# A change to a kernel

A Trainium2 kernel in Tile for eight cores. Each change is traced through the code before it is run; then its result is given, and at the end why.

## The inputs

From the reference program:

~~~python
kernel_name = 'mk_vit_tower_d1_tok_img768_r4_3629e8'
~~~

The reference program's inputs, by name, type and shape, before any split over the cores:

~~~text
x: bfloat16 [8, 3, 128, 128]
L0_tok_W: bfloat16 [192, 768]
L0_tok_b: bfloat16 [192]
L0_attn_Wq: bfloat16 [192, 192]
L0_attn_bq: bfloat16 [192]
L0_attn_Wk: bfloat16 [192, 192]
L0_attn_bk: bfloat16 [192]
L0_attn_Wv: bfloat16 [192, 192]
L0_attn_bv: bfloat16 [192]
L0_attn_Wo: bfloat16 [192, 192]
L0_attn_bo: bfloat16 [192]
L0_ffn_gate_w: bfloat16 [32, 192]
L0_ffn_W1: bfloat16 [32, 192, 512]
L0_ffn_b1: bfloat16 [32, 512]
L0_ffn_W2: bfloat16 [32, 512, 512]
L0_ffn_b2: bfloat16 [32, 512]
L0_ffn_W3: bfloat16 [32, 512, 64]
L0_ffn_b3: bfloat16 [32, 64]
L0_ffn_Wl: bfloat16 [32, 64, 192]
L0_ffn_bl: bfloat16 [32, 192]
~~~

## The kernel

This version passes the check below.

~~~python
import numpy as np
import ml_dtypes
from concourse import mybir
import concourse.bass as bass
BF = mybir.dt.bfloat16
F16 = mybir.dt.float16
F32 = mybir.dt.float32
I32 = mybir.dt.int32
U32 = mybir.dt.uint32
ALU = mybir.AluOpType
ACTF = mybir.ActivationFunctionType
AX = mybir.AxisListType
CORES = ("core_a", "core_b", "hbm")
CAP = 72
NE = 4
ORDER = (3, 2, 1, 0)
PAIR = 128
NPASS = 8
WARM0 = 5
WARM1 = 4
def input_shard_spec():
    ex = lambda n: (CORES,) + (None,) * (n - 1)
    return {
        "x": ex(4),
        "L0_ffn_W1": ex(3), "L0_ffn_b1": ex(2),
        "L0_ffn_W2": ex(3), "L0_ffn_b2": ex(2),
        "L0_ffn_W3": ex(3), "L0_ffn_b3": ex(2),
        "L0_ffn_Wl": ex(3), "L0_ffn_bl": ex(2),
    }
def _consts():
    bf = ml_dtypes.bfloat16
    f16 = np.float16
    parts = {}
    parts["identh"] = np.eye(128).astype(f16)
    ang = np.arange(64)[:, None] / 10000.0 ** (np.arange(0, 16, 2) / 16.0)[None, :]
    cos = np.tile(np.concatenate([np.cos(ang)] * 2, 1), (1, 12))
    sin = np.tile(np.concatenate([-np.sin(ang), np.sin(ang)], 1), (1, 12))
    parts["cos"] = np.concatenate([cos * -0.25, cos], 0).astype(f16)
    parts["sin"] = np.concatenate([sin * -0.25, sin], 0).astype(f16)
    m = np.where(np.arange(64)[None, :] > np.arange(64)[:, None], 1e30, 0.0)
    parts["cmask"] = np.concatenate([m, m], 0).astype(bf)
    d = np.arange(128)
    parts["hmask"] = np.stack([(d // 16) % 2 == 0, (d // 16) % 2 == 1], 1).astype(f16)
    early = list(parts)
    p = np.arange(128)
    sel = (p[:, None, None] % 16 == np.arange(64)[None, None, :] % 16) & (np.arange(4)[None, :, None] == np.arange(64)[None, None, :] // 16)
    parts["sel"] = sel.reshape(128, 256).astype(bf)
    parts["tri"] = (np.arange(128)[:, None] <= np.arange(128)[None, :]).astype(bf)
    it = np.stack([np.arange(1, CAP + 1), np.arange(CAP, 0, -1)] * (NE // 2), 1)
    parts["iota"] = np.broadcast_to(it.reshape(1, -1), (128, CAP * NE)).astype(f16)
    ind = np.zeros((128, 4, CAP))
    for k in range(4):
        ind[k, k, :] = 1
    parts["ind"] = ind.reshape(128, -1).astype(bf)
    parts["thr"] = np.broadcast_to((np.arange(1, NPASS) * CAP)[None, :], (128, NPASS - 1)).astype(f16)
    parts["one"] = np.ones((128, NPASS - 1), f16)
    blobs, where = [[], []], {}
    for k, v in parts.items():
        b = 0 if k in early else 1
        where[k] = (b, sum(a.shape[1] for a in blobs[b]), v.shape[1], F16 if v.dtype == f16 else BF)
        blobs[b].append(np.ascontiguousarray(v).view(np.uint16))
    return [np.concatenate(b, 1).view(bf) for b in blobs], where
def kernel(tc, ins, outs):
    nc = tc.nc
    out = outs[0]
    G8 = [list(range(8))]
    V, A, T, P, SY = nc.vector, nc.scalar, nc.tensor, nc.gpsimd, nc.sync
    pid = nc.partition_id()
    blobs, where = _consts()
    blob_d = [nc.inline_tensor(b, name=f"cblob{i}") for i, b in enumerate(blobs)]
    idf_d = nc.inline_tensor(np.eye(32, dtype=np.float32), name="cidf")
    with tc.sbuf_pool(name="sb", bufs=1) as sb, tc.psum_pool(name="ps", bufs=1) as pp:
        def tile(shape, dt, name):
            return sb.tile(shape, dt, name=name)
        def ptile(shape, dt, name):
            return pp.tile(shape, dt, name=name, tag="r", bufs=6)
        x = ins["x"]
        xq = tile([48, 64, 16], BF, "xq")
        wt = tile([96, 2, 768], BF, "wt")
        cb = [tile([128, b.shape[1]], BF, f"cb{i}") for i, b in enumerate(blobs)]
        A.preload_act_table_set("natural_log_exp_and_others")
        SY.dma_start(out=wt[:], in_=ins["L0_tok_W"].rearrange("(t p) f -> p t f", p=96))
        wz = tile([128, 512], BF, "wz")
        V.memset(wz[:], 0.0)
        onesb = tile([128, 128], BF, "onesb")
        V.memset(onesb[:], 1.0)
        identb_t = tile([128, 128], BF, "identb_t")
        P.affine_select(out=identb_t[:], in_=onesb[:], pattern=[[-1, 128]], compare_op=ALU.is_equal, fill=0.0, base=0, channel_multiplier=1)
        for i, eng in ((0, SY), (1, A), (2, SY), (3, A), (4, A), (5, P)):
            n, c = divmod(i, 3)
            eng.dma_start(out=xq[i * 8:(i + 1) * 8], in_=x[0, c, n * 64:(n + 1) * 64, :].rearrange("h (w q) -> w h q", w=8))
        wa = tile([96, 4, 2, 192], BF, "wa")
        wa_d = lambda eng, i: eng.dma_start(out=wa[:, i], in_=ins["L0_attn_" + ("Wq", "Wk", "Wv", "Wo")[i]].rearrange("(p t) f -> p t f", t=2))
        wa_d(SY, 0)
        gw = tile([32, 192], BF, "gw")
        wa_d(SY, 1)
        SY.dma_start(out=gw[:], in_=ins["L0_ffn_gate_w"][:, :])
        wa_d(SY, 2)
        rows = tile([128, 2, 192], BF, "rows")
        V.memset(rows[:], 0.0)
        tb = tile([96, 2, 2], BF, "tb")
        tb16 = tile([96, 2, 2], F16, "tb16")
        with nc.allow_non_contiguous_dma(reason="384 bias elements"):
            P.dma_start(out=tb[:, 0, :], in_=ins["L0_tok_b"].rearrange("(t p) -> p t", p=96))
            P.dma_start(out=rows[0:1, 0, :], in_=ins["L0_tok_b"].rearrange("(o d) -> o d", o=1))
            P.dma_start(out=tb[:, 1, :], in_=ins["L0_attn_bv"].rearrange("(t p) -> p t", p=96))
        P.dma_start(out=cb[0][:], in_=blob_d[0][:, :])
        wa_d(SY, 3)
        idf = tile([32, 32], F32, "idf")
        P.tensor_copy(tb16[:, 1, :], tb[:, 1, :])
        wo32 = tile([96, 2, 192], F32, "wo32")
        P.tensor_copy(wo32[:], wa[:, 3])
        def C(name):
            b, o, n, dt = where[name]
            ap = cb[b][:, o:o + n]
            return ap if dt == BF else ap.bitcast(dt)
        bqk = tile([128, 192], BF, "bqk")
        SY.dma_start(out=bqk[0:64, :], in_=ins["L0_attn_bq"].rearrange("(o d) -> o d", o=1).to_broadcast([64, 192]))
        SY.dma_start(out=bqk[64:128, :], in_=ins["L0_attn_bk"].rearrange("(o d) -> o d", o=1).to_broadcast([64, 192]))
        vblk = tile([128, 2, 3, 2, 16], F16, "vblk")
        V.memset(vblk[:], 0.0)
        rr = tile([128, 2, 2, 3, 32], F16, "rr")
        V.memset(rr[:], 0.0)
        b2 = tile([16, 128], BF, "b2")
        b2z = tile([128, NE, 128], BF, "b2z")
        P.memset(b2z[:], 0.0)
        w1 = tile([97, NE, 2, 512], BF, "w1")
        w2 = tile([128, NE, 4, 512], BF, "w2")
        w3 = tile([128, NE * 4 + 1, 64], BF, "w3")
        P.memset(w3[:, NE * 4, :], 0.0)
        b3 = tile([64, NE], BF, "b3")
        wl = tile([65, NE, 192], BF, "wl")
        b3p = tile([128, 2], BF, "b3p")
        wlp = tile([128, 2, 192], BF, "wlp")
        blz = tile([128, 2, 192], BF, "blz")
        P.memset(blz[:], 0.0)
        own = tile([128, 2, PAIR], BF, "own")
        P.memset(own[:], 0.0)
        w2_d = lambda eng, e0, n: eng.dma_start(out=w2[:, e0:e0 + n], in_=ins["L0_ffn_W2"][e0:e0 + n].rearrange("e (k p) f -> p e k f", p=128))
        SY.dma_start(out=rows[0:1, 1, :], in_=ins["L0_attn_bo"].rearrange("(o d) -> o d", o=1))
        SY.dma_start(out=idf[:], in_=idf_d[:, :])
        SY.dma_start(out=w1[0:96], in_=ins["L0_ffn_W1"].rearrange("e (t p) f -> p e t f", p=96))
        SY.dma_start(out=w1[96:97, :, 1, :], in_=ins["L0_ffn_b1"].rearrange("(o e) f -> o e f", o=1))
        SY.dma_start(out=b2z[0:4], in_=ins["L0_ffn_b2"].rearrange("e (m p) -> m e p", m=4))
        SY.dma_start(out=b2[:], in_=ins["L0_ffn_b2"].rearrange("e (m p) -> (e m) p", m=4))
        SY.dma_start(out=w3[:, 0:NE * 4, :], in_=ins["L0_ffn_W3"].rearrange("e (k p) f -> p (e k) f", p=128))
        SY.dma_start(out=wlp[:], in_=ins["L0_ffn_Wl"].rearrange("(g t) p f -> (t p) g f", t=2))
        with nc.allow_non_contiguous_dma(reason="256 bias elements"):
            SY.dma_start(out=b3p[:], in_=ins["L0_ffn_b3"].rearrange("(g t) p -> (t p) g", t=2))
        SY.dma_start(out=cb[1][:], in_=blob_d[1][:, :])
        for w in range(2):
            SY.dma_start(out=blz[w * 64:w * 64 + 1, :, :], in_=ins["L0_ffn_bl"].rearrange("(g o) f -> o g f", o=2)[w:w + 1])
        w2_d(SY, 2, 2)
        ones = onesb
        cneg = tile([96, 96], F16, "cneg")
        V.memset(cneg[:], -1.0 / 192.0)
        idw = tile([96, 194], BF, "idw")
        V.memset(idw[:, 96:98], -1.0)
        eps = tile([128, 1], F32, "eps")
        V.memset(eps[:], 1e-5)
        xe = tile([97, 2, NE, CAP], BF, "xe")
        P.memset(xe[96:97, 1], 1.0)
        zp = [tile([128, PAIR], BF, f"zp{i}") for i in range(2)]
        for i in range(2):
            P.memset(zp[i][:], 0.0)
        SW = tile([128, 4, 2, PAIR], BF, "SW")
        if 2 * CAP < PAIR:
            P.memset(SW[:], 0.0)
        def warm(n, w=512):
            wps = ptile([128, 512], F32, "wps")
            for _ in range(n):
                T.matmul(wps[:, 0:w], lhsT=wz[:, 0:128], rhs=wz[:, 0:w], start=True, stop=True)
        identb, identh = identb_t[:], C("identh")
        h_ps = pp.tile([128, 192], F32, name="h_ps")
        aux_ps = pp.tile([128, 512], F32, name="aux_ps")
        hT_ps = aux_ps[0:96, 0:128].rearrange("p (t n) -> p t n", t=2)
        EN = mybir.EngineType
        man = lambda: tc.manual_schedule(engines={EN.PE, EN.Activation, EN.DVE})
        with man():
            warm(WARM0)
            warm(1, 256)
            V.tensor_copy(idw[:, 0:96], identb[0:96, 0:96])
            V.tensor_copy(idw[:, 98:194], identb[0:96, 0:96])
            wT = tile([128, 6, 192], F16, "wT")
            nws = tile([128, 6], F32, "nws")
            wTc = tile([128, 6, 192], F16, "wTc")
            center = lambda j: V.tensor_scalar(out=wTc[:, j, :], in0=wT[:, j, :], scalar1=nws[:, j:j + 1], scalar2=None, op0=ALU.add)
            wtv = wt[:].rearrange("p t (h q c) -> p t h q c", h=2, c=3)
            jorder = (0, 2, 4, 1, 3, 5)
            for g, n in ((0, 2), (2, 2), (4, 1), (5, 1)):
                wT_ps = ptile([128, n, 194], F32, "wT_ps")
                for jj in range(n):
                    j = jorder[g + jj]
                    for t in range(2):
                        T.matmul(wT_ps[:, jj, t * 96:t * 96 + 97], lhsT=wtv[:, t, j % 2, :, j // 2], rhs=idw[:, t * 97:t * 97 + 97],
                                 start=(t == 0 and jj == 0), stop=(t == 1), skip_group_check=True)
                src = wT_ps[:].rearrange("p j (t d) -> p j t d", t=2)[:, :, :, 0:96]
                dst = wT[:, g:g + n, :].rearrange("p j (t d) -> p j t d", t=2)
                if g in (0, 4):
                    V.tensor_copy(dst, src)
                    V.tensor_scalar(out=nws[:, g:g + n], in0=wT_ps[:, :, 96], scalar1=1.0 / 192.0, scalar2=None, op0=ALU.mult)
                else:
                    A.copy(dst, src)
                    A.activation(nws[:, g:g + n], wT_ps[:, :, 96], ACTF.Copy, scale=1.0 / 192.0)
            for j in (0, 1):
                center(j)
            A.activation(wTc[:, 2, :], wT[:, 2, :], ACTF.Identity, bias=nws[:, 2:3])
            warm(1, 384)
            xT_ps = [ptile([128, 4, 2, 24], BF, "xT_ps") for _ in range(2)]
            for hf in range(2):
                for i in range(4):
                    T.transpose(xT_ps[hf][:, i].rearrange("p n c -> p (n c)"), xq[:, i * 16 + hf * 8:i * 16 + hf * 8 + 8, :].rearrange("p a b -> p (a b)"), identb[0:48, 0:48])
            xT = tile([128, 2, 3, 2, 2, 4, 8], F16, "xT")
            for hf in range(2):
                for n in range(2):
                    src = xT_ps[hf][:, :, n, :].rearrange("p i (c w) -> p c i w", c=3).unsqueeze(2).to_broadcast([128, 3, 2, 4, 8])
                    (A.copy if hf else V.tensor_copy)(xT[:, hf, :, :, n], src)
            for j in (4, 3, 5):
                center(j)
            A.copy(tb16[:, 0, :], tb[:, 0, :])
            xTd = lambda p: xT[:, jorder[p] % 2, jorder[p] // 2].rearrange("p d n i w -> p (d n i w)")
            xTc = lambda p: xT[:, jorder[p] % 2, jorder[p] // 2, 0].rearrange("p n i w -> p (n i w)")
            waT = tile([96, 4, 2, 192], BF, "waT")
            def wa_t(i, eng):
                wp = ptile([96, 2, 192], BF, "wp")
                for ti in range(2):
                    for to in range(2):
                        T.transpose(wp[:, ti, to * 96:(to + 1) * 96], wa[:, i, to, ti * 96:(ti + 1) * 96], identb[0:96, 0:96])
                eng(waT[:, i].rearrange("k i (p t) -> k i t p", t=2), wp[:].rearrange("k i (t p) -> k i t p", t=2))
            wa_t(0, V.tensor_copy)
            wa_t(1, A.copy)
            def rstd(mv, np_, nm):
                lnv = tile([np_, 1], F32, nm + "ln")
                A.activation(lnv[:], mv[:, 1:2], ACTF.Ln, bias=eps[0:np_, :])
                rs = tile([np_, 1], F32, nm + "rs")
                A.activation(rs[:], lnv[:], ACTF.Exp, scale=-0.5)
                return rs
            for j in range(6):
                T.matmul(h_ps[:], lhsT=xTd(j), rhs=wT[:, j, :], start=(j == 0), stop=False, skip_group_check=True)
            T.matmul(h_ps[:], lhsT=ones[:], rhs=rows[:, 0, :], start=False, stop=False, skip_group_check=True)
            gws = tile([32, 1], F32, "gws")
            gc = tile([32, 192], F32, "gc")
            A.activation(gc[:], gw[:], ACTF.Copy, scale=-1.0 / 192.0, accum_out=gws[:])
            A.activation(gc[:], gw[:], ACTF.Identity, bias=gws[:])
            st1 = tile([128, 6], F32, "st1")
            V.bn_stats(st1[:], h_ps[:])
            mv1 = tile([128, 2], F32, "mv1")
            V.bn_aggr(mv1[:], st1[:])
            rs1 = rstd(mv1, 128, "l1")
            for t in range(2):
                for j in (0, 1, 2, 4, 3, 5):
                    T.matmul(hT_ps[:, t, :], lhsT=wTc[:, j, t * 96:t * 96 + 96], rhs=xTc(j), start=(j == 0 and t == 0), stop=False, skip_group_check=True)
                T.matmul(hT_ps[:, t, :], lhsT=rows[:, 0, t * 96:(t + 1) * 96], rhs=ones[:, 0:64], start=False, stop=False, skip_group_check=True)
            for t in range(2):
                T.matmul(hT_ps.rearrange("p t n -> p (t n)"), lhsT=cneg[:], rhs=tb16[:, 0, t:t + 1].to_broadcast([96, 128]), start=False, stop=False, skip_group_check=True)
            hT = tile([96, 2, 64], F16, "hT")
            V.tensor_copy(hT[:], hT_ps)
            bqk1 = tile([128, 1], BF, "bqk1")
            V.scalar_tensor_tensor(out=bqk1[:], in0=bqk[:, 0:1], scalar=rs1[:], in1=C("cos").bitcast(BF)[:, 0:1], op0=ALU.mult, op1=ALU.add)
            wa_t(2, A.copy)
            gT_ps = aux_ps[0:96, 128:256].rearrange("p (l t e) -> p l t e", l=2, t=2)
            g2_ps = aux_ps[0:96, 256:320].rearrange("p (t e) -> p t e", t=2)
            lg_ps = aux_ps[0:64, 320:352]
            gT = tile([96, 2, 2, 32], F32, "gT")
            g2 = tile([96, 2, 2, 32], F16, "g2")
            qk_ps = ptile([128, 192], F32, "qk_ps")
            v_ps = ptile([128, 192], F32, "v_ps")
            for dst, ii in ((qk_ps, (0, 1)), (v_ps, (2, 2))):
                for t in range(2):
                    for hf in range(2):
                        T.matmul(dst[hf * 64:hf * 64 + 64, :], lhsT=hT[:, t, :], rhs=waT[:, ii[hf], t, :], start=(t == 0), stop=(t == 1), skip_group_check=True)
            for hh in range(2):
                sl = slice(hh * 64, hh * 64 + 64)
                A.activation(vblk[sl, :, :, hh, :].rearrange("p a g e -> p (a g) e"),
                             v_ps[sl, :].rearrange("p (ag hh e) -> p ag hh e", hh=2, e=16)[:, :, hh, :], ACTF.Copy, scale=rs1[sl, :])
            for t in range(2):
                for l, src in enumerate((gc[:, t * 96:(t + 1) * 96], gc[:].rearrange("e (p t) -> e t p", t=2)[:, t])):
                    T.matmul(gT_ps[:, l, t], lhsT=src, rhs=idf[:], start=False, stop=True, skip_group_check=True)
            A.copy(gT[:], gT_ps)
            wa_t(3, A.copy)
            for hf in range(2):
                for t in range(2):
                    T.matmul(g2_ps[:, hf], lhsT=wo32[:, t, hf * 96:hf * 96 + 96], rhs=gT[:, 1, t], start=False, stop=(t == 1), skip_group_check=True)
            A.copy(g2[:, 0], g2_ps)
            warm(2)
            s_ps = [ptile([128, 2, 64], F32, "s_ps") for _ in range(3)]
            for g in range(3):
                T.matmul(s_ps[g][:], lhsT=identb, rhs=C("cmask").unsqueeze(1).to_broadcast([128, 2, 64]), start=True, stop=False, skip_group_check=True)
            tq = tile([128, 192], F16, "tq")
            V.scalar_tensor_tensor(out=tq[:], in0=qk_ps[:], scalar=rs1[:], in1=bqk[:], op0=ALU.mult, op1=ALU.add)
            u = tile([128, 192], F16, "u")
            V.tensor_tensor(out=u[:], in0=tq[:], in1=C("cos"), op=ALU.mult)
            vv = tile([128, 192], F16, "vv")
            r4 = lambda ap: ap.rearrange("p (h s e) -> p h s e", s=2, e=8)
            V.tensor_tensor(out=r4(vv[:]), in0=r4(tq[:])[:, :, ::-1, :], in1=r4(C("sin")), op=ALU.mult)
            hd = lambda ap: ap.rearrange("p (f g h e) -> p f h g e", f=2, g=3, h=2)
            V.tensor_tensor(out=rr[:, :, :, :, 0:16], in0=hd(u[:]), in1=hd(vv[:]), op=ALU.add)
            qkT = tile([96, 2, 2, 128], F16, "qkT")
            rT_ps = [ptile([96, 2, 128], F16, "rT_ps") for _ in range(2)]
            for hf in range(2):
                for hh in range(2):
                    T.transpose(rT_ps[hf][:, hh, :], rr[:, hf, hh].rearrange("p g e -> p (g e)"), identh)
                (V.tensor_copy if hf else A.copy)(qkT[:, hf], rT_ps[hf][:])
            warm(1)
            for g in range(3):
                for hf in range(2):
                    for hh in range(2):
                        r = slice(g * 32, g * 32 + 32)
                        T.matmul(s_ps[g][hf * 64:hf * 64 + 64, hh, :], lhsT=qkT[r, hf, hh, 0:64], rhs=qkT[r, hf, hh, 64:128], start=False, stop=True, skip_group_check=True)
            T.matmul(h_ps[0:64, :], lhsT=ones[:, 0:64], rhs=rows[:, 1, :], start=False, stop=False, skip_group_check=True)
            for t in range(2):
                T.matmul(h_ps[0:64, :], lhsT=tb16[:, 1, t:t + 1].to_broadcast([96, 64]), rhs=waT[:, 3, t, :], start=False, stop=False, skip_group_check=True)
            for td in range(2):
                T.matmul(hT_ps[:, td, :], lhsT=rows[:, 1, td * 96:(td + 1) * 96], rhs=ones[:, 0:64], start=False, stop=False, skip_group_check=True)
                for t in range(2):
                    T.matmul(hT_ps[:, td, :], lhsT=waT[:, 3, t, td * 96:(td + 1) * 96], rhs=tb16[:, 1, t:t + 1].to_broadcast([96, 64]), start=False, stop=False, skip_group_check=True)
            warm(1)
            h2T = tile([96, 2, 64], F32, "h2T")
            V.tensor_tensor(out=g2[:, 1], in0=g2_ps, in1=g2[:, 0], op=ALU.subtract)
            mx = tile([128, 6], F32, "mx")
            ssub = tile([128, 6, 64], F32, "ssub")
            pe = tile([128, 6, 64], F16, "pe")
            sm = tile([128, 6], F32, "sm")
            ri = tile([128, 6], F32, "ri")
            pT_ps = [ptile([128, 3 - i, 128], F16, "pT_ps") for i in (1, 2)]
            pT = tile([128, 3, 128], F16, "pT")
            o_ps = ptile([128, 96], F32, "oa_ps")
            gsl = [slice(2 * g, 2 * g + 2) for g in range(3)]
            for g in range(3):
                V.tensor_reduce(out=mx[:, gsl[g]], in_=s_ps[g][:], axis=AX.X, op=ALU.min)
            V.tensor_tensor(out=ssub[:, gsl[2], :], in0=mx[:, gsl[2]].unsqueeze(2).to_broadcast([128, 2, 64]), in1=s_ps[2][:], op=ALU.subtract)
            for g in range(3):
                if g < 2:
                    for hh in range(2):
                        A.activation(pe[:, 2 * g + hh, :], s_ps[g][:, hh, :], ACTF.Exp, scale=-1.0, bias=mx[:, 2 * g + hh:2 * g + hh + 1])
                else:
                    A.activation(pe[:, gsl[g], :], ssub[:, gsl[g], :], ACTF.Exp)
                T.transpose(pT_ps[g // 2][:, g % 2, :], pe[:, gsl[g], :].rearrange("p a b -> p (a b)"), identh)
            warm(1)
            A.copy(h2T[:], hT_ps)
            A.copy(pT[:, 0:2, :], pT_ps[0][:])
            for g in range(3):
                V.tensor_reduce(out=sm[:, gsl[g]], in_=pe[:, gsl[g], :], axis=AX.X, op=ALU.add)
            V.tensor_copy(pT[:, 2, :], pT_ps[1][:, 0, :])
            V.reciprocal(ri[:], sm[:])
            for g in range(3):
                for hf in range(2):
                    T.matmul(o_ps[hf * 64:hf * 64 + 64, g * 32:g * 32 + 32], lhsT=pT[:, g, hf * 64:hf * 64 + 64], rhs=vblk[:, hf, g].rearrange("p a e -> p (a e)"), start=True, stop=True, skip_group_check=True)
            for t in range(2):
                T.matmul(lg_ps, lhsT=h2T[:, t, :], rhs=gT[:, 0, t, :], start=False, stop=False, skip_group_check=True)
            on = tile([128, 6, 16], F16, "on")
            V.tensor_tensor(out=on[:], in0=o_ps[:].rearrange("p (h e) -> p h e", e=16), in1=ri[:].unsqueeze(2).to_broadcast([128, 6, 16]), op=ALU.mult)
            oT_ps = ptile([96, 128], F16, "oT_ps")
            warm(1)
            warm(1, 128)
            T.transpose(oT_ps[:], on[:].rearrange("p h e -> p (h e)"), identh)
            warm(1)
            oT = tile([96, 128], F16, "oT")
            A.copy(oT[:], oT_ps[:])
            for l in range(2):
                for t in range(2):
                    T.matmul(lg_ps, lhsT=oT[:, t * 64:t * 64 + 64], rhs=g2[:, l, t, :], start=False, stop=(l == 1 and t == 1), skip_group_check=True)
            for t in range(2):
                T.matmul(h_ps[0:64, :], lhsT=oT[:, t * 64:t * 64 + 64], rhs=waT[:, 3, t, :], start=False, stop=False, skip_group_check=True)
            st2 = tile([64, 6], F32, "st2")
            pm = tile([64, 32], BF, "pm")
            pay = tile([64, 224], BF, "pay")
            m8 = tile([64, 8], F32, "m8")
            lc = tile([64, 32], F32, "lc")
            mr = tile([64, 32], F32, "mr")
            V.max(m8[:], lg_ps)
            V.bn_stats(st2[:], h_ps[0:64, :])
            V.memset(m8[:, 2:8], -3e38)
            mv2 = tile([64, 2], F32, "mv2")
            V.bn_aggr(mv2[:], st2[:])
            V.match_replace(mr[:], m8[:], lg_ps, 3e38)
            rs2 = rstd(mv2, 64, "l2")
            V.tensor_scalar(out=lc[:], in0=lg_ps, scalar1=m8[:, 0:1], scalar2=None, op0=ALU.subtract)
            V.tensor_scalar(out=pm[:], in0=mr[:], scalar1=1e38, scalar2=None, op0=ALU.is_ge)
            V.tensor_scalar(out=pay[:, 0:192], in0=h_ps[0:64, :], scalar1=mv2[:, 0:1], scalar2=rs2[:], op0=ALU.subtract, op1=ALU.mult)
            A.activation(pay[:, 192:224].bitcast(F16), lc[:], ACTF.Exp, scale=rs2[:])
            A.preload_act_table_set("gelu_and_others")
            w2_d(A, ORDER[2], 1)
            w2_d(A, ORDER[3], 1)
            A.dma_start(out=wl[0:64], in_=ins["L0_ffn_Wl"].rearrange("e p f -> p e f"))
            A.dma_start(out=wl[64:65], in_=ins["L0_ffn_bl"].rearrange("(o e) f -> o e f", o=1))
            with nc.allow_non_contiguous_dma(reason="256 bias elements"):
                A.dma_start(out=b3[:], in_=ins["L0_ffn_b3"].rearrange("e p -> p e"))
            b2T_ps = ptile([128, 16], BF, "b2T_ps")
            T.transpose(b2T_ps[:], b2[:], identb[0:16, 0:16])
            b2T = tile([128, 16], F32, "b2T")
            V.tensor_copy(b2T[:], b2T_ps[:])
            warm(WARM1)
        every = tile([128, 4, 224], BF, "every")
        mask = tile([128, 4, 32], BF, "mask")
        with tc.collective(replica_groups=G8, shared_outs=[mask[:], every[:]], sems=2) as cc:
            cc.remote_dma_broadcast_einops(mask[:], pm[:], remote_sem=cc.sems[0], repeat="R (a p) f -> S (R p) a f", sizes={"a": 4})
            cc.remote_dma_broadcast_einops(every[:], pay[:], remote_sem=cc.sems[1], repeat="R (a p) f -> S (R p) a f", sizes={"a": 4})
            cc.wait_inc(cc.sems[0], 16, acquire=[mask[:]])
            cc.wait_inc(cc.sems[1], 16, acquire=[every[:]])
        em = tile([128, 4, 32], F32, "em")
        den = tile([128, 4], F32, "den")
        zz = tile([128, 4], F32, "zz")
        den2 = tile([128, 4], F32, "den2")
        rden = tile([128, 4], F32, "rden")
        key = tile([128, 4, NE], F16, "key")
        wme = tile([128, 4, NE], F16, "wme")
        S = tile([128, 4, CAP, NE], BF, "S")
        iota = C("iota").rearrange("p (s e) -> p s e", e=NE)
        ST = tile([128, 2, 4, 128], BF, "ST")
        h1 = tile([128, NE, 4, CAP], BF, "h1")
        h2 = tile([128, NE, 4, CAP], BF, "h2")
        osb = tile([128, 2, 192], BF, "osb")
        swo = tile([128, 4, 2, PAIR], BF, "swo")
        cnt = tile([128, NE], F32, "cnt")
        pairs = tile([128, 2], F32, "pairs")
        full = tile([128, 1], F32, "full")
        kept = tile([128, 1], F32, "kept")
        y = [tile([128, 2, 192], BF, f"y{i}") for i in range(2)]
        cmax = tile([128, 1], F32, "cmax")
        over = tile([128, NPASS - 1], F32, "over")
        over2 = tile([128, 1], F32, "over2")
        nover = tile([128, 1], I32, "nover")
        def gather():
            xa_ps = [ptile([96, CAP], F32, "xa_ps") for _ in range(2)]
            xb_ps = [ptile([96, CAP, NE - 1], F32, "xb_ps") for _ in range(2)]
            for a in range(4):
                for es in (slice(3, 4), slice(0, 3)) if a == 0 else (slice(0, 4),):
                    V.tensor_tensor(out=S[:, a, :, es], in0=iota[:, :, es], in1=key[:, a, es].unsqueeze(1).to_broadcast([128, CAP, es.stop - es.start]), op=ALU.is_equal)
                for t in range(2):
                    T.matmul(xa_ps[t][:], lhsT=every[:, a, t * 96:(t + 1) * 96], rhs=S[:, a, :, NE - 1], start=(a == 0), stop=(a == 3))
                for t in range(2):
                    T.matmul(xb_ps[t][:], lhsT=every[:, a, t * 96:(t + 1) * 96], rhs=S[:, a, :, 0:NE - 1], start=(a == 0), stop=(a == 3))
            exa = every[:].bitcast(F16)[:, :, 192:224]
            V.tensor_copy(cnt[:], cnt_ps[:])
            V.tensor_tensor(out=em[:], in0=exa, in1=mask[:], op=ALU.mult)
            V.tensor_reduce(out=zz[:], in_=exa, axis=AX.X, op=ALU.add)
            A.copy(xe[0:96, 0, NE - 1], xa_ps[0][:])
            V.tensor_copy(xe[0:96, 1, NE - 1], xa_ps[1][:])
            for es in (slice(2, 3), slice(0, 2)):
                for t, op in enumerate((A.copy, V.tensor_copy)):
                    op(xe[0:96, t, es], xb_ps[t][:].rearrange("p s e -> p e s")[:, es])
            V.tensor_reduce(out=den[:], in_=em[:], axis=AX.X, op=ALU.add)
        def weights(_):
            V.scalar_tensor_tensor(out=den2[:], in0=zz[:], scalar=1e-20, in1=den[:], op0=ALU.mult, op1=ALU.add)
            V.reciprocal(rden[:], den2[:])
            V.tensor_tensor(out=wme[:], in0=em[:, :, bass.ds(pid * NE, NE)], in1=rden[:].unsqueeze(2).to_broadcast([128, 4, NE]), op=ALU.mult)
            ov, up = 2 * CAP - PAIR, PAIR - CAP
            Sg = S[:].rearrange("p a s (g w) -> p a w g s", w=2)
            wg = wme[:].rearrange("p a (g w) -> p a w g", w=2)
            lo = max(ov, 0)
            for a in range(4):
                P.tensor_tensor(out=SW[:, a, :, up + lo:], in0=Sg[:, a, 1, :, lo:], in1=wg[:, a, 1].unsqueeze(2).to_broadcast([128, 2, CAP - lo]), op=ALU.mult)
            V.tensor_tensor(out=SW[:, :, :, 0:CAP], in0=Sg[:, :, 0], in1=wg[:, :, 0].unsqueeze(3).to_broadcast([128, 4, 2, CAP]), op=ALU.mult)
            if ov > 0:
                P.tensor_tensor(out=swo[:, :, :, 0:ov], in0=Sg[:, :, 1, :, 0:ov], in1=wg[:, :, 1].unsqueeze(3).to_broadcast([128, 4, 2, ov]), op=ALU.mult)
            for w in range(2):
                r = slice(w * 64, w * 64 + 64)
                V.tensor_tensor(out=own[r, :, w * up:w * up + CAP], in0=iota[r, :, w].unsqueeze(1).to_broadcast([64, 2, CAP]),
                                in1=cnt[r].rearrange("p (g w) -> p g w", w=2)[:, :, w].unsqueeze(2).to_broadcast([64, 2, CAP]), op=ALU.is_le)
            V.tensor_copy(hres[32:64, :], h_ps[32:64, :])
            if ov > 0:
                V.tensor_tensor(out=SW[:, :, :, up:CAP], in0=SW[:, :, :, up:CAP], in1=swo[:, :, :, 0:ov], op=ALU.add)
        def overflow(_):
            cg = cnt[:].rearrange("p (g w) -> p g w", w=2)
            V.tensor_reduce(out=cmax[:], in_=cnt[:], axis=AX.X, op=ALU.max)
            V.tensor_tensor(out=pairs[:], in0=cg[:, :, 0], in1=cg[:, :, 1], op=ALU.add)
            V.scalar_tensor_tensor(out=over[:], in0=C("thr"), scalar=cmax[:], in1=C("one"), op0=ALU.is_lt, op1=ALU.mult, accum_out=over2[:])
            V.tensor_reduce(out=full[:], in_=pairs[:], axis=AX.X, op=ALU.max)
            V.tensor_scalar(out=full[:], in0=full[:], scalar1=float(PAIR), scalar2=None, op0=ALU.is_gt)
            V.tensor_tensor(out=nover[:], in0=over2[:], in1=full[:], op=ALU.add)
        def experts():
            y_ps = []
            def layer1(e):
                p1 = ptile([128, 4, CAP], F32, "p1")
                for t in range(2):
                    for m in range(4):
                        T.matmul(p1[:, m, :], lhsT=w1[0:96 + t, e, t, m * 128:m * 128 + 128], rhs=xe[0:96 + t, t, e, :], start=(t == 0 and m == 0), stop=(t == 1), skip_group_check=True)
                A.activation(h1[:, e], p1[:], ACTF.Gelu)
            def slots_t(g):
                st_ps = ptile([128, 4, PAIR], BF, "st_ps")
                for a in range(4):
                    T.transpose(st_ps[:, a, :], SW[:, a, g, :], identb)
                (A.copy if g == 1 else V.tensor_copy)(ST[:, g], st_ps[:])
            def layer2(e):
                mm_bias = e in ORDER[2:]
                p2 = p2l if e == ORDER[3] else ptile([128, 4, CAP], F32, "p2")[:]
                if mm_bias and e != ORDER[3]:
                    T.matmul(p2.rearrange("p m s -> p (m s)"), lhsT=b2z[:, e, :], rhs=C("ind"), start=True, stop=False, skip_group_check=True)
                for m in range(4):
                    for k in range(4):
                        T.matmul(p2[:, m, :], lhsT=w2[:, e, k, m * 128:m * 128 + 128], rhs=h1[:, e, k, :], start=(k == 0 and not mm_bias), stop=(k == 3), skip_group_check=True)
                if mm_bias:
                    A.activation(h2[:, e], p2, ACTF.Gelu)
                else:
                    for m in range(4):
                        A.activation(h2[:, e, m], p2[:, m, :], ACTF.Gelu, bias=b2T[:, e * 4 + m:e * 4 + m + 1])
            def layer3(e):
                z_ps = ptile([128, CAP], F32, "z_ps")
                g, w = e // 2, e % 2
                r, c = slice(w * 64, w * 64 + 64), slice(w * (PAIR - CAP), w * (PAIR - CAP) + CAP)
                for k in range(4):
                    i = e * 4 + k - w
                    T.matmul(z_ps[:], lhsT=w3[:, i:i + 2, :].rearrange("p k f -> p (k f)"), rhs=h2[:, e, k, :], start=(k == 0), stop=(k == 3))
                V.scalar_tensor_tensor(out=zp[g][r, c], in0=z_ps[r, :], scalar=b3p[r, g:g + 1], in1=own[r, g, c], op0=ALU.add, op1=ALU.mult)
            oo_ps = [None, None]
            def out_bias(g):
                n = 2 - g
                oo_ps[g] = [ptile([PAIR, 192 // n], F32, "oo_ps") for _ in range(n)]
                for i, p in enumerate(oo_ps[g]):
                    T.matmul(p[:], lhsT=own[:, g, :], rhs=blz[:, g, i * 192 // n:(i + 1) * 192 // n], start=True, stop=False)
            def outp(g):
                n = 2 - g
                for i, p in enumerate(oo_ps[g]):
                    c = slice(i * 192 // n, (i + 1) * 192 // n)
                    T.matmul(p[:], lhsT=zp[g][:], rhs=wlp[:, g, c], start=False, stop=True)
                    (A.copy if i == n - 1 else V.tensor_copy)(osb[:, g, c], p[:])
            def combine(g):
                if g == 1:
                    y_ps.extend(ptile([128, 192], F32, "y_ps") for _ in range(4))
                for a in range(4):
                    T.matmul(y_ps[a][:], lhsT=ST[:, g, a, :], rhs=osb[:, g, :], start=(g == 1), stop=(g == 0))
            for f, e in ((weights, 0), (layer1, 3), (layer1, 2), (layer1, 1), (layer2, 3), (layer1, 0), (layer2, 2), (layer2, 1), (overflow, 0),
                         (layer2, 0), (layer3, 3), (layer3, 2), (slots_t, 1), (layer3, 1), (out_bias, 1), (layer3, 0), (outp, 1), (slots_t, 0), (out_bias, 0),
                         (outp, 0), (combine, 1), (combine, 0)):
                f(e)
            return y_ps
        with man():
            cum = ptile([128, 4, NE], F32, "cum")
            mloc = mask[:, :, bass.ds(pid * NE, NE)]
            T.matmul(cum[:], lhsT=C("tri"), rhs=mloc, start=True, stop=False)
            for a in range(3):
                T.matmul(cum[:, a + 1:4, :], lhsT=ones[:], rhs=mask[:, a, bass.ds(pid * NE, NE)].unsqueeze(1).to_broadcast([128, 3 - a, NE]), start=False, stop=(a == 2))
            V.tensor_tensor(out=key[:], in0=cum[:], in1=mloc, op=ALU.mult)
            p2l = aux_ps[:, 0:4 * CAP].rearrange("p (m s) -> p m s", m=4)
            T.matmul(aux_ps[:, 0:4 * CAP], lhsT=b2z[:, ORDER[3], :], rhs=C("ind"), start=True, stop=False, skip_group_check=True)
            cnt_ps = ptile([128, NE], F32, "cnt_ps")
            for a in range(4):
                T.matmul(cnt_ps[:], lhsT=ones[:], rhs=mask[:, a, bass.ds(pid * NE, NE)], start=(a == 0), stop=(a == 3))
            gather()
            hres = tile([64, 192], F32, "hres")
            y_ps = experts()
            for a in range(4):
                (A.copy if a % 2 else V.tensor_copy)(y[a // 2][:, a % 2, :], y_ps[a][:])
        one = lambda ap: ap.rearrange("p o f -> p (o f)")
        nx = nc.values_load(nover[0:1, 0:1], min_val=0, max_val=NPASS)
        with tc.If(nx > 0):
            V.tensor_scalar(out=kept[:], in0=full[:], scalar1=-1.0, scalar2=1.0, op0=ALU.mult, op1=ALU.add)
            for i in range(2):
                P.tensor_scalar(out=y[i][:], in0=y[i][:], scalar1=kept[:], scalar2=None, op0=ALU.mult)
            V.tensor_scalar(out=kept[:], in0=kept[:], scalar1=float(CAP), scalar2=None, op0=ALU.mult)
            V.tensor_scalar(out=key[:], in0=key[:], scalar1=kept[:], scalar2=None, op0=ALU.subtract)
            with tc.For_i(0, nx):
                with tc.For_i(0, NE) as e:
                    ec = bass.ds(e, 1)
                    So = tile([128, 4, CAP], BF, "So")
                    V.tensor_tensor(out=So[:], in0=iota[:, :, 0].unsqueeze(1).to_broadcast([128, 4, CAP]), in1=key[:, :, ec].to_broadcast([128, 4, CAP]), op=ALU.is_equal)
                    xo_ps = ptile([96, 2, CAP], F32, "xo_ps")
                    for t in range(2):
                        for a in range(4):
                            T.matmul(xo_ps[:, t, :], lhsT=every[:, a, t * 96:(t + 1) * 96], rhs=So[:, a, :], start=(a == 0), stop=(a == 3), skip_group_check=True)
                    V.tensor_copy(xe[0:96, :, 0, :], xo_ps[:])
                    SWo = tile([128, 4, CAP], BF, "SWo")
                    V.tensor_tensor(out=SWo[:], in0=So[:], in1=wme[:, :, ec].to_broadcast([128, 4, CAP]), op=ALU.mult)
                    st_ps = ptile([CAP, 4, 128], BF, "sto_ps")
                    for a in range(4):
                        T.transpose(st_ps[:, a, :], SWo[:, a, :], identb)
                    V.tensor_copy(ST[0:CAP, 0], st_ps[:])
                    p1 = ptile([128, 4, CAP], F32, "p1o")
                    for m in range(4):
                        for t in range(2):
                            T.matmul(p1[:, m, :], lhsT=one(w1[0:96 + t, ec, t, m * 128:m * 128 + 128]), rhs=xe[0:96 + t, t, 0, :], start=(t == 0), stop=(t == 1), skip_group_check=True)
                    A.activation(h1[:, 0], p1[:], ACTF.Gelu)
                    p2 = ptile([128, 4, CAP], F32, "p2o")
                    T.matmul(p2[:].rearrange("p m s -> p (m s)"), lhsT=one(b2z[:, ec, :]), rhs=C("ind"), start=True, stop=False, skip_group_check=True)
                    for m in range(4):
                        for k in range(4):
                            T.matmul(p2[:, m, :], lhsT=one(w2[:, ec, k, m * 128:m * 128 + 128]), rhs=h1[:, 0, k, :], start=False, stop=(k == 3), skip_group_check=True)
                    A.activation(h2[:, 0], p2[:], ACTF.Gelu)
                    z_ps = ptile([128, CAP], F32, "zo_ps")
                    for k in range(4):
                        T.matmul(z_ps[:], lhsT=one(w3[:, bass.ds(e * 4 + k, 2), :]), rhs=h2[:, 0, k, :], start=(k == 0), stop=(k == 3))
                    zt = tile([65, CAP], BF, "zt")
                    V.memset(zt[64:65], 1.0)
                    V.tensor_scalar(out=zt[0:64, :], in0=z_ps[0:64, :], scalar1=b3[0:64, ec], scalar2=None, op0=ALU.add)
                    oo_ps = ptile([CAP, 192], F32, "ooo_ps")
                    T.matmul(oo_ps[:], lhsT=zt[:], rhs=one(wl[:, ec, :]), start=True, stop=True)
                    V.tensor_copy(osb[0:CAP, 0, :], oo_ps[:])
                    for i in range(2):
                        yo_ps = ptile([128, 2, 192], F32, "yo_ps")
                        for a in range(2):
                            T.matmul(yo_ps[:, a, :], lhsT=ST[0:CAP, 0, 2 * i + a, :], rhs=osb[0:CAP, 0, :], start=(a == 0), stop=(a == 1), skip_group_check=True)
                        yo = tile([128, 2, 192], BF, "yo")
                        V.tensor_copy(yo[:], yo_ps[:])
                        P.tensor_tensor(out=y[i][:], in0=y[i][:], in1=yo[:], op=ALU.add)
                V.tensor_scalar(out=key[:], in0=key[:], scalar1=float(CAP), scalar2=None, op0=ALU.subtract)
        ya = [tile([128, 2, 192], BF, f"ya{i}") for i in range(2)]
        fin = [tile([32, 192], BF, f"fin{i}") for i in range(2)]
        ev = [tile([128, 384], BF, f"ev{i}") for i in range(2)]
        sel = C("sel").rearrange("p (a t) -> p a t", a=4)
        with tc.collective(replica_groups=G8, shared_outs=[t[:] for t in ya + ev], sems=4) as cc:
            for i in range(2):
                cc.remote_dma_broadcast_einops(ya[i][:], y[i][:], remote_sem=cc.sems[i], rearrange="R (S p) a f -> S (R p) a f")
            for i in range(2):
                cc.wait_inc(cc.sems[i], 16, acquire=[ya[i][:]])
            warm(2)
            for i in range(2):
                s_ps = h_ps if i == 0 else ptile([64, 192], F32, "s1_ps")
                r = slice(i * 32, i * 32 + 32)
                for a in range(2):
                    T.matmul(s_ps[r, :], lhsT=sel[:, 2 * i + a, r], rhs=ya[i][:, a, :], start=(a == 0 and i == 1), stop=(a == 1), skip_group_check=True)
                if i == 0:
                    V.tensor_copy(fin[i][:], s_ps[r, :])
                else:
                    V.tensor_tensor(out=fin[i][:], in0=s_ps[r, :], in1=hres[r, :], op=ALU.add)
            for i in range(2):
                cc.remote_dma_broadcast_einops(ev[i][:], fin[i][:], remote_sem=cc.sems[2 + i], repeat="R (p t) f -> S (R p) (t f)", sizes={"t": 2})
            for i in range(2):
                cc.wait_inc(cc.sems[2 + i], 16, acquire=[ev[i][:]])
        for i, eng in enumerate((P, SY)):
            eng.dma_start(out=out[:, :, :].rearrange("b (h p t) f -> h b p (t f)", h=2, t=2)[i], in_=ev[i][:])
~~~

## The check

Each version is built for the chip and then run in the instruction-level simulator with its race detector on. The run must end, and the outputs must be finite and agree with the reference within bounds. A version can fail by a data race, a semaphore race, a deadlock, NaN or inf, wrong values, a read of memory that it has not written, or a refusal by the build. The simulator fills memory that was never written with NaN and refuses most reads of bytes that still belong to an earlier tile. Tile gives a tile its slot at its first write; tiles of one tag take their slots in the order in which the code first writes them, while other ready work may be reordered; a deadlock over slots is found when the kernel is built.

## Change 1, to the kernel above

~~~diff
--- before.py
+++ after.py
@@ -68,7 +68,6 @@
     pid = nc.partition_id()
     blobs, where = _consts()
     blob_d = [nc.inline_tensor(b, name=f"cblob{i}") for i, b in enumerate(blobs)]
-    idf_d = nc.inline_tensor(np.eye(32, dtype=np.float32), name="cidf")
     with tc.sbuf_pool(name="sb", bufs=1) as sb, tc.psum_pool(name="ps", bufs=1) as pp:
         def tile(shape, dt, name):
             return sb.tile(shape, dt, name=name)
@@ -107,6 +106,7 @@
         P.dma_start(out=cb[0][:], in_=blob_d[0][:, :])
         wa_d(SY, 3)
         idf = tile([32, 32], F32, "idf")
+        P.tensor_copy(idf[:], identb_t[0:32, 0:32])
         P.tensor_copy(tb16[:, 1, :], tb[:, 1, :])
         wo32 = tile([96, 2, 192], F32, "wo32")
         P.tensor_copy(wo32[:], wa[:, 3])
@@ -138,7 +138,6 @@
         P.memset(own[:], 0.0)
         w2_d = lambda eng, e0, n: eng.dma_start(out=w2[:, e0:e0 + n], in_=ins["L0_ffn_W2"][e0:e0 + n].rearrange("e (k p) f -> p e k f", p=128))
         SY.dma_start(out=rows[0:1, 1, :], in_=ins["L0_attn_bo"].rearrange("(o d) -> o d", o=1))
-        SY.dma_start(out=idf[:], in_=idf_d[:, :])
         SY.dma_start(out=w1[0:96], in_=ins["L0_ffn_W1"].rearrange("e (t p) f -> p e t f", p=96))
         SY.dma_start(out=w1[96:97, :, 1, :], in_=ins["L0_ffn_b1"].rearrange("(o e) f -> o e f", o=1))
         SY.dma_start(out=b2z[0:4], in_=ins["L0_ffn_b2"].rearrange("e (m p) -> m e p", m=4))
@@ -258,11 +257,15 @@
             bqk1 = tile([128, 1], BF, "bqk1")
             V.scalar_tensor_tensor(out=bqk1[:], in0=bqk[:, 0:1], scalar=rs1[:], in1=C("cos").bitcast(BF)[:, 0:1], op0=ALU.mult, op1=ALU.add)
             wa_t(2, A.copy)
-            gT_ps = aux_ps[0:96, 128:256].rearrange("p (l t e) -> p l t e", l=2, t=2)
+            gT_ps = ptile([96, 2, 2, 32], F32, "gT_ps")
             g2_ps = aux_ps[0:96, 256:320].rearrange("p (t e) -> p t e", t=2)
             lg_ps = aux_ps[0:64, 320:352]
             gT = tile([96, 2, 2, 32], F32, "gT")
             g2 = tile([96, 2, 2, 32], F16, "g2")
+            for t in range(2):
+                for l, src in enumerate((gc[:, t * 96:(t + 1) * 96], gc[:].rearrange("e (p t) -> e t p", t=2)[:, t])):
+                    T.matmul(gT_ps[:, l, t], lhsT=src, rhs=idf[:], start=(t == 0 and l == 0), stop=True, skip_group_check=True)
+            A.copy(gT[:], gT_ps[:])
             qk_ps = ptile([128, 192], F32, "qk_ps")
             v_ps = ptile([128, 192], F32, "v_ps")
             for dst, ii in ((qk_ps, (0, 1)), (v_ps, (2, 2))):
@@ -273,16 +276,10 @@
                 sl = slice(hh * 64, hh * 64 + 64)
                 A.activation(vblk[sl, :, :, hh, :].rearrange("p a g e -> p (a g) e"),
                              v_ps[sl, :].rearrange("p (ag hh e) -> p ag hh e", hh=2, e=16)[:, :, hh, :], ACTF.Copy, scale=rs1[sl, :])
-            for t in range(2):
-                for l, src in enumerate((gc[:, t * 96:(t + 1) * 96], gc[:].rearrange("e (p t) -> e t p", t=2)[:, t])):
-                    T.matmul(gT_ps[:, l, t], lhsT=src, rhs=idf[:], start=False, stop=True, skip_group_check=True)
-            A.copy(gT[:], gT_ps)
             wa_t(3, A.copy)
             for hf in range(2):
                 for t in range(2):
                     T.matmul(g2_ps[:, hf], lhsT=wo32[:, t, hf * 96:hf * 96 + 96], rhs=gT[:, 1, t], start=False, stop=(t == 1), skip_group_check=True)
-            A.copy(g2[:, 0], g2_ps)
-            warm(2)
             s_ps = [ptile([128, 2, 64], F32, "s_ps") for _ in range(3)]
             for g in range(3):
                 T.matmul(s_ps[g][:], lhsT=identb, rhs=C("cmask").unsqueeze(1).to_broadcast([128, 2, 64]), start=True, stop=False, skip_group_check=True)
@@ -295,13 +292,20 @@
             V.tensor_tensor(out=r4(vv[:]), in0=r4(tq[:])[:, :, ::-1, :], in1=r4(C("sin")), op=ALU.mult)
             hd = lambda ap: ap.rearrange("p (f g h e) -> p f h g e", f=2, g=3, h=2)
             V.tensor_tensor(out=rr[:, :, :, :, 0:16], in0=hd(u[:]), in1=hd(vv[:]), op=ALU.add)
+            A.copy(g2[:, 0], g2_ps)
             qkT = tile([96, 2, 2, 128], F16, "qkT")
             rT_ps = [ptile([96, 2, 128], F16, "rT_ps") for _ in range(2)]
             for hf in range(2):
                 for hh in range(2):
                     T.transpose(rT_ps[hf][:, hh, :], rr[:, hf, hh].rearrange("p g e -> p (g e)"), identh)
                 (V.tensor_copy if hf else A.copy)(qkT[:, hf], rT_ps[hf][:])
-            warm(1)
+            for td in range(2):
+                T.matmul(hT_ps[:, td, :], lhsT=rows[:, 1, td * 96:(td + 1) * 96], rhs=ones[:, 0:64], start=False, stop=False, skip_group_check=True)
+                for t in range(2):
+                    T.matmul(hT_ps[:, td, :], lhsT=waT[:, 3, t, td * 96:(td + 1) * 96], rhs=tb16[:, 1, t:t + 1].to_broadcast([96, 64]), start=False, stop=False, skip_group_check=True)
+            h2T = tile([96, 2, 64], F32, "h2T")
+            A.copy(h2T[:], hT_ps)
+            V.tensor_tensor(out=g2[:, 1], in0=g2_ps, in1=g2[:, 0], op=ALU.subtract)
             for g in range(3):
                 for hf in range(2):
                     for hh in range(2):
@@ -310,13 +314,9 @@
             T.matmul(h_ps[0:64, :], lhsT=ones[:, 0:64], rhs=rows[:, 1, :], start=False, stop=False, skip_group_check=True)
             for t in range(2):
                 T.matmul(h_ps[0:64, :], lhsT=tb16[:, 1, t:t + 1].to_broadcast([96, 64]), rhs=waT[:, 3, t, :], start=False, stop=False, skip_group_check=True)
-            for td in range(2):
-                T.matmul(hT_ps[:, td, :], lhsT=rows[:, 1, td * 96:(td + 1) * 96], rhs=ones[:, 0:64], start=False, stop=False, skip_group_check=True)
-                for t in range(2):
-                    T.matmul(hT_ps[:, td, :], lhsT=waT[:, 3, t, td * 96:(td + 1) * 96], rhs=tb16[:, 1, t:t + 1].to_broadcast([96, 64]), start=False, stop=False, skip_group_check=True)
             warm(1)
-            h2T = tile([96, 2, 64], F32, "h2T")
-            V.tensor_tensor(out=g2[:, 1], in0=g2_ps, in1=g2[:, 0], op=ALU.subtract)
+            for t in range(2):
+                T.matmul(lg_ps, lhsT=h2T[:, t, :], rhs=gT[:, 0, t, :], start=False, stop=False, skip_group_check=True)
             mx = tile([128, 6], F32, "mx")
             ssub = tile([128, 6, 64], F32, "ssub")
             pe = tile([128, 6, 64], F16, "pe")
@@ -337,7 +337,6 @@
                     A.activation(pe[:, gsl[g], :], ssub[:, gsl[g], :], ACTF.Exp)
                 T.transpose(pT_ps[g // 2][:, g % 2, :], pe[:, gsl[g], :].rearrange("p a b -> p (a b)"), identh)
             warm(1)
-            A.copy(h2T[:], hT_ps)
             A.copy(pT[:, 0:2, :], pT_ps[0][:])
             for g in range(3):
                 V.tensor_reduce(out=sm[:, gsl[g]], in_=pe[:, gsl[g], :], axis=AX.X, op=ALU.add)
@@ -346,8 +345,6 @@
             for g in range(3):
                 for hf in range(2):
                     T.matmul(o_ps[hf * 64:hf * 64 + 64, g * 32:g * 32 + 32], lhsT=pT[:, g, hf * 64:hf * 64 + 64], rhs=vblk[:, hf, g].rearrange("p a e -> p (a e)"), start=True, stop=True, skip_group_check=True)
-            for t in range(2):
-                T.matmul(lg_ps, lhsT=h2T[:, t, :], rhs=gT[:, 0, t, :], start=False, stop=False, skip_group_check=True)
             on = tile([128, 6, 16], F16, "on")
             V.tensor_tensor(out=on[:], in0=o_ps[:].rearrange("p (h e) -> p h e", e=16), in1=ri[:].unsqueeze(2).to_broadcast([128, 6, 16]), op=ALU.mult)
             oT_ps = ptile([96, 128], F16, "oT_ps")
~~~

### Trace

1. Hunks in order.
 - `idf_d` inline tensor removed.
 - `P.tensor_copy(idf[:], identb_t[0:32, 0:32])` added on GpSimd, bf16 to fp32, SBUF to SBUF.
 - The `SY.dma_start(out=idf[:]...)` removed.
 - `gT_ps` moves from `aux_ps[0:96, 128:256]` to a tile of tag "r" (6 slots); its four matmuls and `A.copy(gT[:], gT_ps[:])` move before `qk_ps`; the first matmul gets `start=True`.
 - Old gT block removed; `A.copy(g2[:, 0], g2_ps)` moves after `rr`; `warm(2)` removed.
 - hT bias matmuls, `h2T` copy and the g2 subtract move before the score matmuls, replacing `warm(1)`.
 - The `lg_ps` h2T matmuls move up, before the softmax.

2. Who writes `idf` first? `identb_t` is written in full by `P.affine_select` from `onesb`, earlier on the same queue. Rows 0..31, columns 0..31 give the 32x32 identity, exact in fp32. Both operands are SBUF, legal for GpSimd, and both start at partition 0. Tile orders the read after the write. `idf[:]` has no other writer, and `idf_d` no other reader.

3. Do the bits of the aux bank still work? The bank's first `start=True` is the hT matmul `start=(j == 0 and t == 0)`, M=96, clearing quadrants 0..2. Afterwards hT columns 0..127 have bits set. g2 columns 256..319 are clear, so its t=0 matmul overwrites and t=1 adds; likewise lg columns 320..351. Taking gT out of columns 128..255 changes none of this. The only other aux `start=True` is `p2l`, after lg and hT are read, as before.

4. gT in its own bank: order t=0,l=0 (start), t=0,l=1, t=1,l=0, t=1,l=1. The first clears the 2 KiB bank over quadrants 0..2 and writes columns 0..31. The other three hit cleared columns 64..95, 32..63, 96..127, and overwrite. Size is 2*2*32*4 = 512 bytes, one bank. Each element is written once, so later matmuls do not disturb it. lhsT is gc fp32 and rhs is fp32, as before.

5. Slots: does the manual order deadlock on six slots? First-write order around the change is wp(2), gT_ps, qk_ps, v_ps, wp(3), s_ps x3, rT_ps x2. The tenure of each slot matters.
 - wp(2) is freed by A.copy, gT_ps by the next A.copy; neither waits on later PE work.
 - v_ps is freed by the two vblk activations, wp(3) by its A.copy.
 - qk_ps lives until `tq` on DVE, which needs only qk_ps, rs1 and bqk.
 At s_ps, live tiles are qk plus three; rT adds two: six at most, and qk is freed by `tq` first. The removed `warm(2)` and `warm(1)` only took slots. pT_ps x2 later need rT slots, freed by the qkT copies before the scores. o_ps follows with s_ps(3), pT(2): six with qk and rT gone, plus `wps` from warm in between. After the scores `warm(1)` takes one slot: 3+1; then pT 3+2; then `warm(1)` makes six, freed after its own matmuls; then o_ps takes a sixth. This tail is unchanged.

6. In-order cycles in the manual schedule: ACT order is now wa_t(2), gT copy, vblk x2, wa_t(3), g2 copy, qkT hf=0, h2T copy, exps. The gT copy waits for PE gT matmuls, which wait for gc (ACT, earlier) and idf (Pool). The g2 copy waits on g2 matmuls (wo32, gT), earlier on PE. The h2T copy waits for hT matmuls, placed after the rT transposes and ahead of the scores; PE transposes need `rr`, DVE, earlier. DVE's subtract follows the qkT hf=1 copy and needs g2[:,0], already issued on ACT. No backward edge appears.

7. Is `hT_ps` used too early? `V.tensor_copy(hT[:], hT_ps)` reads before the bias is added, a WAR that Tile tracks. The bias matmuls accumulate on columns 0..127, bits set. `waT[:, 3]` is written by wa_t(3) before, `tb16[:, 1]` by Pool, `rows[:,1]` by memset and DMA. The h2T copy then sees the full sum.

8. The lg matmuls: t=0 finds clear bits in columns 320..351 and overwrites; t=1 adds; the later oT ones add. Does the early lg write collide with DVE's g2 subtract in the same bank? The PSUM page of the Trainium skill makes a same bank × quadrant overlap an error, and Tile serializes accesses of two engines to one bank in a tensor; `aux_ps` is one tensor. The subtract precedes lg in written order, so lg waits for it. The h2T dependency also orders lg after ACT's read.

9. Operands of the subtract: one PSUM input `g2_ps`, one SBUF; legal. The g2 values are the same high and low split. Removed warms affect only speed.

10. Forecast: the riskiest new access is gT_ps with one `start=True` among four column blocks, closed by the disjoint columns of step 4; the slot count in step 5 reaches six without a cycle. A pass is expected.

Verdict before the run: it passes the check (chance of passing: 88 in 100).

### Result

The version passed the check.

## Why change 1 passed

A near version read memory that it had not written, or went out of bounds:

~~~text
concourse.bass_interp.WorkerFailure: Worker process crashed during simulation: 1 (exit code 1), 2 (exit code 1), 3 (exit code 1), 4 (exit code 1), 5 (exit code 1), 6 (exit code 1), 7 (exit code 1), 8 (exit code 1)
Worker 1 raised RuntimeError: Attempt to read data for psum tensor gT_ps_315 (id: 15) accessed memory that's potentially conflicting with
- wT_ps_228 (line 76, id: 8)
(The other workers' errors are in this exception's `raised`, and on stderr.)
~~~

From that version to this one:

~~~diff
--- before.py
+++ after.py
@@ -69,5 +69,4 @@
     blobs, where = _consts()
     blob_d = [nc.inline_tensor(b, name=f"cblob{i}") for i, b in enumerate(blobs)]
-    idf_d = nc.inline_tensor(np.eye(32, dtype=np.float32), name="cidf")
     with tc.sbuf_pool(name="sb", bufs=1) as sb, tc.psum_pool(name="ps", bufs=1) as pp:
         def tile(shape, dt, name):
@@ -108,4 +107,5 @@
         wa_d(SY, 3)
         idf = tile([32, 32], F32, "idf")
+        P.tensor_copy(idf[:], identb_t[0:32, 0:32])
         P.tensor_copy(tb16[:, 1, :], tb[:, 1, :])
         wo32 = tile([96, 2, 192], F32, "wo32")
@@ -139,5 +139,4 @@
         w2_d = lambda eng, e0, n: eng.dma_start(out=w2[:, e0:e0 + n], in_=ins["L0_ffn_W2"][e0:e0 + n].rearrange("e (k p) f -> p e k f", p=128))
         SY.dma_start(out=rows[0:1, 1, :], in_=ins["L0_attn_bo"].rearrange("(o d) -> o d", o=1))
-        SY.dma_start(out=idf[:], in_=idf_d[:, :])
         SY.dma_start(out=w1[0:96], in_=ins["L0_ffn_W1"].rearrange("e (t p) f -> p e t f", p=96))
         SY.dma_start(out=w1[96:97, :, 1, :], in_=ins["L0_ffn_b1"].rearrange("(o e) f -> o e f", o=1))
@@ -266,5 +265,5 @@
             for t in range(2):
                 for l, src in enumerate((gc[:, t * 96:(t + 1) * 96], gc[:].rearrange("e (p t) -> e t p", t=2)[:, t])):
-                    T.matmul(gT_ps[:, l, t], lhsT=src, rhs=idf[:], start=False, stop=True, skip_group_check=True)
+                    T.matmul(gT_ps[:, l, t], lhsT=src, rhs=idf[:], start=(t == 0 and l == 0), stop=True, skip_group_check=True)
             A.copy(gT[:], gT_ps[:])
             qk_ps = ptile([128, 192], F32, "qk_ps")
@@ -307,4 +306,5 @@
             h2T = tile([96, 2, 64], F32, "h2T")
             A.copy(h2T[:], hT_ps)
+            V.tensor_tensor(out=g2[:, 1], in0=g2_ps, in1=g2[:, 0], op=ALU.subtract)
             for g in range(3):
                 for hf in range(2):
@@ -318,5 +318,4 @@
             for t in range(2):
                 T.matmul(lg_ps, lhsT=h2T[:, t, :], rhs=gT[:, 0, t, :], start=False, stop=False, skip_group_check=True)
-            V.tensor_tensor(out=g2[:, 1], in0=g2_ps, in1=g2[:, 0], op=ALU.subtract)
             mx = tile([128, 6], F32, "mx")
             ssub = tile([128, 6, 64], F32, "ssub")
~~~

The riskiest edit is moving `gT_ps` out of `aux_ps` into its own tile of tag "r". In `aux_ps` the columns 128..255 had been cleared by the hT group's `start=(j == 0 and t == 0)`, so `start=False` overwrote there. A recycled tag slot carries no such promise: bits set by the slot's earlier user make `start=False` add to that user's leftovers.

The line that keeps it right is `start=(t == 0 and l == 0)`. The first matmul clears the 2 KiB bank over quadrants 0..2 and overwrites its own 32 columns; the other three blocks then meet clear bits and overwrite. This clearing rule is the PSUM page's.

The near version had `start=False` on all four. Its message says an access to `gT_ps` met bytes of `wT_ps`: an accumulating matmul reads what it adds to, so the likely reader is the gT matmul, though the message names no instruction. The differing lines also cover `idf` and the g2 subtract, but neither touches a `wT_ps` slot.

The new `idf` source also holds: `identb_t` is written in full on GpSimd before `P.tensor_copy(idf[:], identb_t[0:32, 0:32])`, both SBUF.

On a chip. No chip run of this version is shown, and a pass in the simulator leaves that open.

The trace in hindsight. The forecast was right. Step 4 decided it: one start, four disjoint 32-column blocks. It did not say what stale bits in a reused slot would have done; the near run shows it.

Step 5 is false at "At s_ps, live tiles are qk plus three": `v_ps` and the `wp` of `wa_t(3)` precede s_ps too and may still be held there. Its six for rT is only an upper bound, since qk is freed by `tq` before rT is written, as the step itself says. Its "makes six" for the second `warm(1)` and its "o_ps takes a sixth" count s_ps tiles that are no longer in use: PE runs the three transposes into `pT_ps` first, and these wait for the exps, by which time every s_ps tile has had its last read. The result settles the slot doubt and the order doubt of step 6.

To carry over. When a PSUM accumulation moves from columns of a bank that an earlier start cleared into a recycled tag slot, check that its first matmul now has start=True and that its later blocks use disjoint columns.
